# A change to a kernel

A Trainium2 kernel in raw Bass. Each change is traced through the code before it is run; then its result is given, and at the end why.

## The inputs

The reference program's inputs, by name, type and shape:

~~~text
x: float32 [8192, 64]
adj: int32 [8192, 8192]
L0_gnn_entity_embs: float32 [8192, 64]
L0_gnn_W: float32 [64, 64]
L0_gnn_a: float32 [128, 1]
L1_gnn_W: float32 [2, 64, 64]
L1_gnn_lin_w: float32 [2, 128, 32]
L1_gnn_lin_b: float32 [2, 32]
L1_gnn_attn: float32 [2, 32, 1]
L1_gnn_mlp_w: float32 [192, 64]
L1_gnn_mlp_b: float32 [64]
~~~

## The kernel

This version passes the check below. Parts that the changes do not touch are left out, as marked.

~~~python
from contextlib import ExitStack
import concourse.bass as bass
from concourse import mybir
ALU = mybir.AluOpType
ACT = mybir.ActivationFunctionType
F32 = mybir.dt.float32
BF16 = mybir.dt.bfloat16
FP8 = mybir.dt.float8e4
I32 = mybir.dt.int32
U8 = mybir.dt.uint8
ONE8 = 56
AX = mybir.AxisListType.X
P = 128
N = 8192
C = 64
HID = 32
CE = C + 1
NT = N // P
# ... lines 19 to 25 stand in the diff
NLAYER = 3
ALPHA = 0.2
# ... lines 28 to 54 stand in the diff
        at.setdefault(u * T_UNITS // UNITS, []).append(u)
    return at
UNIT_AT = unit_slots()
UNIT_AT_0 = {(u + 1) * T_UNITS // UNITS: [u] for u in range(UNITS)}
def build(nc, x, adj, ent, W0, a0, W12, lin_w, lin_b, attn, mlp_w, mlp_b, out):
    with ExitStack() as ctx:
        def sb(name, shape, dt=F32):
            return ctx.enter_context(nc.sbuf_tensor(name, shape, dt))
        def ps(name, shape, dt=F32):
            return ctx.enter_context(nc.psum_tensor(name, shape, dt))
        def sem(name):
            return ctx.enter_context(nc.semaphore(name))
        mask_d = nc.dram_tensor("mask_d", [NB, CH, P, RT * CW], U8).ap()
        uv_d = nc.dram_tensor("uv_d", [NLAYER, 2, N], F32).ap()
        xy_d = nc.dram_tensor("xy_d", [2, N, 2 * C], F32).ap()
        mask = sb("mask", [P, 2, CH, RT, CW], U8)
# ... lines 71 to 78 stand in the diff
        z = sb("z", [P, RT, C])
# ... lines 80 to 90 stand in the diff
        pw = sb("pw", [P, RT, CH])
        w4 = sb("w4", [P, RT])
        ns = sb("ns", [P, RT])
        nm = sb("nm", [P, RT])
# ... lines 95 to 97 left out
        mrow = sb("mrow", [3, 2, BI], BF16)
        rden = sb("rden", [P, RT])
        mom = sb("mom", [P, RT])
        mom2 = sb("mom2", [P, RT])
# ... lines 102 to 108 stand in the diff
        att = sb("att", [C, 2, HID])
        lbx = sb("lbx", [HID, 2, CE])
        attc = sb("attc", [HID, 2, 2])
        wld = xin[0:C, 0:NLAYER, 0:C]
        junk = sb("junk", [P, 2, CW], U8)
        ident = sb("ident", [P, P])
        identb = sb("identb", [P, P], BF16)
# ... lines 116 to 122 stand in the diff
        miscAb = miscA[:, :].bitcast(BF16)
        s_w = sem("weights_landed")
        s_zero = sem("memsets_done")
        s_const = sem("constants_done")
        s_wt = sem("w_turned")
# ... lines 128 to 138 stand in the diff
        s_fsum = sem("feature_sum_done")
        s_fsume = sem("feature_sum_out")
        s_start = sem("layer_start_done")
        s_stage = [sem(f"adjacency_landed{i}") for i in range(RT)]
        s_mask = sem("mask_unit_made")
        s_unit = sem("unit_minimum_done")
        s_mload = [sem(f"mask_loaded{i}") for i in range(2 * CH)]
# ... lines 146 to 154 stand in the diff
        s_startseq = sem("layer_start_steps")
        s_headseq = sem("head_steps")
        s_tailseq = [sem(f"tail_steps{l}") for l in range(NLAYER)]
# ... lines 158 to 163 stand in the diff
        s_ex = sem("tail_exp_done")
        s_mom = sem("variance_done")
# ... lines 166 to 169 left out
        s_om = sem("next_products")
        s_oe = sem("next_products_out")
# ... lines 172 to 174 left out
        s_rstd2 = sem("last_rstd_done")
        s_fin = sem("result_done")
# ... lines 177 to 184 stand in the diff
            body(2, 0, True, True)
            with eng.Fori(0, (NB - 4) // 2) as k:
                body(2 * k + 3, 1, True, True)
                body(2 * k + 4, 0, True, True)
            body(NB - 1, 1, False, True)
        adj_v = adj.rearrange("(b r p) (c w) -> b c r p w", r=RT, p=P, w=CW)
        x_v = x.rearrange("(b r p) c -> b p r c", r=RT, p=P)
        ent_v = ent.rearrange("(b r p) c -> b p r c", r=RT, p=P)
# ... lines 193 to 196 left out
        def _(sp):
            n_w = 0
            def w_load(dst, src):
                sp.dma_start(dst, src).then_inc(s_w, 16)
            sp.wait_ge(s_zero, 4)
            w_load(wld[:, 0, :], W0)
            w_load(wld[:, 1:3, :], W12.rearrange("l f g -> f l g"))
            w_load(wcat[0:C, 0:2, 0:C], W12.rearrange("l f g -> f l g"))
            w_load(wcat[0:C, :, C + 2:WC], mlp_w.rearrange("(l f) g -> f l g", l=NLAYER))
            w_load(wcat[C:CE, 0, C + 2:WC], mlp_b.rearrange("(o g) -> o g", o=1))
            with nc.allow_non_contiguous_dma(reason="a few hundred weights"):
# ... lines 208 to 210 left out
                for l in range(2):
                    w_load(att[:, l, :], attn[l].rearrange("h o -> o h").broadcast_to([C, HID]))
# ... lines 213 to 218 stand in the diff
            def xin_load(l, b):
                if l == 0:
                    sp.dma_start(xin[:, :, 0:C], x_v[b]).then_inc(s_xin, 16)
                else:
                    sp.dma_start(xin[:, :, :], xy_v[l - 1, b]).then_inc(s_xin, 16)
            def xin_free(l, b):
                if isinstance(b, int) and b == 0 and l != 1:
                    return
                if l < 2:
                    sp.wait_ge(s_x1, 16 * blk(l, b))
                else:
                    sp.wait_ge(s_mom2, b)
            def units(l, b, par):
                for u in range(UNITS):
                    c, r = divmod(u, RT)
                    if l == 0:
                        if not (isinstance(b, int) and b == 0 and c == 0):
                            sp.wait_ge(s_mask, blk(0, b) * UNITS + u - RT + 1)
                        sp.dma_start(stage[:, r, :], adj_v[b, c, r]).then_inc(s_stage[r], 16)
                        if r == RT - 1 and c > 0:
                            store(b, c - 1, par)
                    elif r == 0:
                        sp.dma_start(mask[:, par, c, :, :].rearrange("p r w -> p (r w)"),
# ... lines 242 to 244 left out
            def store(b, c, par):
                sp.wait_ge(s_mask, (b * CH + c + 1) * RT)
                sp.dma_start(mask_d[b, c], mask[:, par, c, :, :].rearrange("p r w -> p (r w)")).then_inc(
                    s_mst[par * CH + c], 16)
# ... lines 249 to 269 stand in the diff
                def body(b, par, head, tail):
                    if tail:
                        xin_free(l, b - 1)
# ... lines 273 to 290 stand in the diff
        def _(pool):
            for n, (m, v) in enumerate((
                    (wcat[:, :, :], 0.0), (wt[:, :, :], 0.0), (lbx[:, :, :], 0.0), (attc[:, :, :], 0.0),
                    (half[:, :], -0.5), (ones[:, :], 1.0), (ones3[:, :], 1.0), (ht[C:CE, :], 1.0),
                    (feat[:, :, :, C:CE], 1.0), (identb[:, :], 0.0), (nbig[:, :], 0.0), (ident[:, :], 0.0))):
                nc.gpsimd.memset(m, v).then_inc(s_zero, 1)
                pool.wait_ge(s_zero, n + 1)
# ... lines 298 to 314 stand in the diff
                    pool.wait_ge(s_mom2, b + 1)
                    nc.gpsimd.tensor_tensor(rstd[:, :], mom2[:, :], half[:, :], ALU.pow).then_inc(s_rstd2, 1)
                    pool.wait_ge(s_fin, b + 1)
                    nc.gpsimd.dma_start(out_v[b], pj[:, :, :]).then_inc(s_out, 16)
            for l in range(NLAYER):
                with pool.Fori(0, NB) as b:
                    tail(l, b)
        @block.scalar
        def _(act):
# ... lines 324 to 374 stand in the diff
                nc.scalar.activation(e[:, :, :], e[:, :, :], ACT.Exp).then_inc(s_ex, 1)
            def columns_out(l, b):
# ... lines 377 to 394 stand in the diff
                        elif not (isinstance(b, int) and b == 0 and l == 0):
                            act.wait_ge(s_y, blk(l, b))
# ... lines 397 to 407 stand in the diff
                if t == T_EXP:
                    tail_exp(l, b)
# ... lines 410 to 439 stand in the diff
            pe.wait_ge(s_const, 3)
            pe.wait_ge(s_w, 16 * 14)
            pe.wait_ge(s_setup, SEQ_SETUP)
            for l in range(NLAYER):
# ... lines 444 to 504 stand in the diff
                    for r in range(RT):
                        mm = nc.tensor.transpose(miscA[:, r * CE:(r + 1) * CE], acc_s[:, r * P:(r + 1) * P],
                                                 ident[0:CE, 0:CE])
                    mm.then_inc(s_gt, 1)
                if t == T_HT:
                    for r in range(RT):
# ... lines 511 to 517 stand in the diff
                                pe.wait_ge(s_oe, 4 * blk(l, b))
                        else:
                            pe.wait_ge(s_oe, 4 * blk(l, b) + 1)
                        for r in range(2):
                            mm = nc.tensor.matmul(miscB[:, r * WC:(r + 1) * WC],
# ... lines 523 to 537 stand in the diff
                    mm = nc.tensor.matmul(miscB[:, 0:CE], ones[:, :], feat[:, l % 2, j, :], start=(j == 0),
# ... lines 539 to 561 stand in the diff
        @block.vector
        def _(dve):
            dv = nc.vector
            def step(ins, seq, n):
                ins.then_inc(seq, 1)
                dve.wait_ge(seq, n)
            dve.wait_ge(s_w, 16 * 14)
            for l in range(2):
                for s in range(2):
# ... lines 571 to 582 stand in the diff
                if l > 0 and r == 0:
                    landed = 16 * ((b - par) // 2 + 1) if isinstance(b, int) else 8 * (b - par) + 16
                    dve.wait_ge(s_mload[par * CH + c], 16 * (l - 1) * (NB // 2) + landed)
                    dv.memset(st[:, 8 + c:9 + c], 0.0)
                dv.tensor_tensor_reduce(out=junk[:, u % 2, :], in0=mask[:, par, c, r, :], in1=vw[:, c * CW:(c + 1) * CW],
                                        scale=1.0, scalar=2.0, op0=ALU.add, op1=ALU.min,
                                        accum_out=pw[:, r, c:c + 1]).then_inc(s_unit, 1)
            def head(l, b, par):
                at = blk(l, b) * SEQ_HEAD
                dve.wait_ge(s_unit, (blk(l, b) + 1) * UNITS)
                step(dv.tensor_reduce(w4[:, :], pw[:, :, :], AX, ALU.min), s_headseq, at + 1)
                step(dv.tensor_scalar(emp[:, par, :], w4[:, :], 1.0, None, ALU.is_ge), s_headseq, at + 2)
                step(dv.scalar_tensor_tensor(ns[:, :], w4[:, :], st[:, 4:5], nuv[:, bass.ds(b * RT, RT)], ALU.mult,
# ... lines 596 to 602 stand in the diff
                step(dv.tensor_copy(parts[:, :, 0], nm[:, :]), s_headseq, at + 6)
                step(dv.tensor_tensor(r1[:, :], nm[:, :], parts[:, :, 0], ALU.subtract), s_headseq, at + 7)
                step(dv.tensor_copy(parts[:, :, 1], r1[:, :]), s_headseq, at + 8)
                step(dv.tensor_tensor(nm[:, :], r1[:, :], parts[:, :, 1], ALU.subtract), s_headseq, at + 9)
                dv.tensor_copy(parts[:, :, 2], nm[:, :]).then_inc(s_split, 1)
            def spread(a):
                return a.rearrange("p (r o) -> p r o", o=1).broadcast_to([P, RT, C])
            def row_sums_to_means(src, seq, at):
                step(dv.tensor_reduce(mom[:, :], src, AX, ALU.add), seq, at + 1)
                step(dv.tensor_scalar(mom[:, :], mom[:, :], 1.0 / C, None, ALU.mult), seq, at + 2)
            def variances(src):
                for r in range(RT):
                    ins = dv.tensor_tensor_reduce(out=z[:, r, :], in0=src[:, r, :], in1=src[:, r, :], scale=1.0 / C,
                                                  scalar=EPS, op0=ALU.mult, op1=ALU.add, accum_out=mom2[:, r:r + 1])
                return ins
            def tail_aggregate(l, b, par):
                seq, at = s_tailseq[l], b * SEQ_TAIL[l]
                dve.wait_ge(s_gt, blk(l, b) + 1)
                dve.wait_ge(s_fsume, l + 1)
                for r in range(RT):
                    ins = dv.scalar_tensor_tensor(g[:, r, :], fsum[:, :], emp[:, par, r:r + 1],
                                                  miscA[:, r * CE:(r + 1) * CE], ALU.mult, ALU.add)
                step(ins, seq, at + 1)
                step(dv.reciprocal(rden[:, :], g[:, :, C]), seq, at + 2)
                step(dv.tensor_tensor(z[:, :, :], g[:, :, 0:C], spread(rden[:, :]), ALU.mult), seq, at + 3)
                dve.wait_ge(s_xin, 16 * (blk(l, b) + 1))
                if l == 0:
                    step(dv.tensor_tensor(z[:, :, :], z[:, :, :], xin[:, :, 0:C], ALU.add), seq, at + 4)
                if not (l == 0 and isinstance(b, int) and b == 0):
                    dve.wait_ge(s_htt, blk(l, b))
                dv.tensor_scalar(hn[:, :, :], z[:, :, :], 0.0, -1.0, ALU.max, ALU.add)
                dv.tensor_scalar(e[:, :, :], z[:, :, :], 0.0, None, ALU.min).then_inc(s_ga, 1)
            def tail_features(l, b):
                seq, at = s_tailseq[l], b * SEQ_TAIL[l] + (4 if l == 0 else 3)
                dve.wait_ge(s_ex, blk(l, b) + 1)
                step(dv.tensor_tensor(hn[:, :, :], hn[:, :, :], e[:, :, :], ALU.add), seq, at + 1)
                if l == 0:
                    step(dv.tensor_tensor(hn[:, :, :], hn[:, :, :], xin[:, :, 0:C], ALU.add), seq, at + 2)
                    row_sums_to_means(hn[:, :, :], seq, at + 2)
                    step(dv.tensor_tensor(hn[:, :, :], hn[:, :, :], spread(mom[:, :]), ALU.subtract), seq, at + 5)
                    variances(hn).then_inc(s_mom, 1)
                else:
                    step(dv.tensor_scalar(z[:, :, :], xin[:, :, 0:C], ALPHA, None, ALU.mult), seq, at + 2)
                    dv.scalar_tensor_tensor(hn[:, :, :], hn[:, :, :], 1.0 - ALPHA, z[:, :, :], ALU.mult,
                                            ALU.add).then_inc(s_h, 1)
            def tail_norm(b):
                dve.wait_ge(s_rstd, b + 1)
                dv.tensor_tensor(hn[:, :, :], hn[:, :, :], spread(rstd[:, :]), ALU.mult).then_inc(s_h, 1)
            def tail_output(l, b):
                dve.wait_ge(s_oe, 4 * blk(l, b) + 2)
                yb = xin[:, :, C:2 * C]
                if l == 0:
                    dve.wait_ge(s_h, blk(l, b) + 1)
                    dv.tensor_copy(xin[:, :, 0:C], hn[:, :, :])
                    dv.tensor_tensor(yb, hn[:, :, :], pj[:, :, :], ALU.add).then_inc(s_y, 1)
                elif l == 1:
                    dv.tensor_tensor(yb, yb, pj[:, :, :], ALU.add).then_inc(s_y, 1)
                else:
                    seq, at = s_tailseq[l], b * SEQ_TAIL[l] + 5
                    step(dv.tensor_tensor(pj[:, :, :], yb, pj[:, :, :], ALU.add), seq, at + 1)
                    row_sums_to_means(pj[:, :, :], seq, at + 1)
                    step(dv.tensor_tensor(pj[:, :, :], pj[:, :, :], spread(mom[:, :]), ALU.subtract), seq, at + 4)
                    variances(pj).then_inc(s_mom2, 1)
            def tail_result(b):
                dve.wait_ge(s_rstd2, b + 1)
                dv.tensor_tensor(pj[:, :, :], pj[:, :, :], spread(rstd[:, :]), ALU.mult).then_inc(s_fin, 1)
            def tail_step(l, b, par, t):
                if t == T_A:
                    tail_aggregate(l, b, par)
                if t == T_B:
                    tail_features(l, b)
                if t == T_C and l == 0:
                    tail_norm(b)
                if t == T_Y:
# ... lines 677 to 689 stand in the diff
                dve.wait_ge(s_vb, 16 * (l + 1))
                step(dv.tensor_reduce(st[:, 0:1], vw[:, :], AX, ALU.max), s_startseq, at + 1)
                step(dv.tensor_reduce(st[:, 1:2], vw[:, :], AX, ALU.min), s_startseq, at + 2)
                step(dv.tensor_tensor(st[:, 2:3], st[:, 1:2], st[:, 0:1], ALU.subtract), s_startseq, at + 3)
                step(dv.tensor_scalar(st[:, 2:3], st[:, 2:3], 1.001, -1e-30, ALU.mult, ALU.add), s_startseq, at + 4)
                step(dv.reciprocal(st[:, 3:4], st[:, 2:3]), s_startseq, at + 5)
                step(dv.tensor_scalar(st[:, 4:5], st[:, 2:3], -1.0, None, ALU.mult), s_startseq, at + 6)
# ... lines 697 to 707 stand in the diff
                    if l * NB * UNITS + u > 1:
# ... lines 709 to 719 stand in the diff
                            if l == 0:
                                for u in range(UNITS + 1):
                                    if t == u * T_UNITS // UNITS:
# ... lines 723 to 726 left out
                                        else:
                                            dv.memset(st[:, 8:9], 0.0)
                                        if u > 0:
                                            unit_min(l, b + 1, 1 - par, u - 1)
                            else:
                                for u in UNIT_AT.get(t, []):
# ... lines 733 to 740 stand in the diff
def kernel(**inputs):
    import numpy as _np
# ... lines 743 to 755 left out
~~~

## The check

Each version is built for the chip and then run in the instruction-level simulator with its race detector on. The run must end, and the outputs must be finite and agree with the reference within bounds. A version can fail by a data race, a semaphore race, a deadlock, NaN or inf, wrong values, a read of memory that it has not written, or a refusal by the build. The simulator fills memory that was never written with NaN and refuses most reads of bytes that still belong to an earlier tile.

## Change 1, to the kernel above

~~~diff
--- before.py
+++ after.py
@@ -19,7 +19,6 @@
 BI = 512
 RT = BI // P
 NB = N // BI
-PAIRS = NT // 2
 CH = 4
 CW = N // CH
 UNITS = CH * RT
@@ -28,27 +27,32 @@
 BIG = 9.0e15
 EPS = 1e-5
 TS = 4
-ZS = 2
+ES = 4
+LAG = 2
+ON_ACT = (frozenset(j for j in range(NT) if j % 5 in (1, 3)), frozenset(), frozenset())
 WC = 2 * C + 2
 SEQ_SETUP = 4
-SEQ_START = 8
+SEQ_PREP = 4
+SEQ_START = 10
 SEQ_HEAD = 9
 SEQ_TAIL = (9, 5, 9)
-T_EVAC = 3
-T_TURN = 4
-T_A = 5
-T_EXP = 7
-T_B = 8
-T_C = 10
-T_HT = 12
-T_HTE = 13
-T_OUT = 14
-T_OUTE = 15
-T_Y = 17
-T_D = 19
-T_UNITS = 24
-T_HEAD = 25
-T_HEADT = 27
+T_EVAC = 6
+T_TURN = 8
+T_A = 10
+T_EXP = 14
+T_B = 17
+T_C = 20
+T_HT = 24
+T_HTE = 26
+T_OUT = 28
+T_OUTE = 30
+T_Y = 35
+T_D = 39
+T_UNITS = 48
+T_HEAD = 50
+T_HEADT = 53
+T_ROWS = 55
+T_UA = 58
 def unit_slots():
     at = {}
     for u in range(UNITS):
@@ -71,8 +75,10 @@
         stage = sb("stage", [P, RT, CW], I32)
         vw = sb("vw", [P, N])
         feat = sb("feat", [P, 2, NT, CE])
-        score = sb("score", [P, TS, 2, BI])
+        prob = sb("prob", [P, TS, BI])
         ub = sb("ub", [P, 2, BI])
+        cb = sb("cb", [P, 2, BI])
+        ua = sb("ua", [P, 2, BI])
         xin = sb("xin", [P, RT, 2 * C])
         acc_s = sb("acc_s", [CE, BI])
         g = sb("g", [P, RT, CE])
@@ -80,11 +86,13 @@
         e = sb("e", [P, RT, C])
         hn = sb("hn", [P, RT, C])
         ht = sb("ht", [CE, BI])
-        uvrow = sb("uvrow", [2, BI])
+        uvrow = sb("uvrow", [2 * RT, P])
+        uvrow0 = z[0:NT, :, :].rearrange("t r c -> t (r c)").rearrange("t (s p) -> t s p", s=2)
+        vu = sb("vu", [P, 2, RT])
         pj = sb("pj", [P, RT, C])
-        v8col = sb("v8col", [P, 2, NT])
-        v2col = sb("v2col", [P, 2, NT])
-        ucol = sb("ucol", [P, 2, NT])
+        v8col = sb("v8col", [P, NT])
+        v2col = sb("v2col", [P, NT])
+        vucol = sb("vucol", [P, 2, 2, NT])
         nuv = sb("nuv", [P, NT])
         st = sb("st", [P, 16])
         fsum = sb("fsum", [P, CE])
@@ -102,7 +110,8 @@
         half = sb("half", [P, RT])
         rstd = sb("rstd", [P, RT])
         wcat = sb("wcat", [CE, NLAYER, WC])
-        wuv0 = sb("wuv0", [CE, 2])
+        w0row = sb("w0row", [P, 2, C])
+        q0 = e[0:C, :, :].rearrange("f r c -> f (r c)").rearrange("f (s p) -> f s p", s=2)
         wt = sb("wt", [C, NLAYER, CE])
         q = sb("q", [C, NLAYER, 2])
         lin = sb("lin", [C, 2, 2, HID])
@@ -116,7 +125,7 @@
         nbig = sb("nbig", [P, P], BF16)
         ones = sb("ones", [P, P])
         ones3 = sb("ones3", [3, P], BF16)
-        zps = ps("zps", [P, ZS, 2, BI])
+        eps = ps("eps", [P, ES, BI])
         acc = ps("acc", [P, 2, BI])
         miscA = ps("miscA", [P, BI])
         miscB = ps("miscB", [P, BI])
@@ -128,11 +137,13 @@
         s_wte = sem("w_turned_out")
         s_wuv = sem("wuv_done")
         s_wcat = sem("wcat_done")
-        s_pin = [sem("prep_ent_landed"), sem("prep_x_landed")]
-        s_ptr = sem("prep_turned")
+        s_x0 = sem("x_landed")
+        s_q0 = sem("a_spread")
+        s_w0 = sem("w0row_done")
+        s_w0e = sem("w0row_out")
+        s_prep = sem("prep_steps")
+        s_pt = sem("prep_turned")
         s_pte = sem("prep_turned_out")
-        s_pmm = sem("prep_products")
-        s_pout = sem("prep_products_out")
         s_feat0 = sem("entity_features_landed")
         s_vb = sem("v_rows_landed")
         s_uvst = sem("uv_rows_stored")
@@ -146,9 +157,10 @@
         s_mst = [sem(f"mask_stored{i}") for i in range(2 * CH)]
         s_ub = [sem("ub_landed0"), sem("ub_landed1")]
         s_xin = sem("xin_landed")
-        s_z = sem("z_built")
-        s_lr = sem("leaky_done")
-        s_add = sem("scores_done")
+        s_prime = sem("banks_primed")
+        s_fill = sem("scores_started_by_dve")
+        s_filla = sem("scores_started_by_act")
+        s_z = sem("scores_masked")
         s_p = sem("probs_done")
         s_main = sem("probs_used")
         s_setup = sem("setup_steps")
@@ -158,6 +170,9 @@
         s_split = sem("maxima_split")
         s_mt = sem("maxima_turned")
         s_mte = sem("maxima_rows_out")
+        s_cb = sem("maxima_spread")
+        s_cbe = sem("maxima_spread_out")
+        s_ua = sem("ua_done")
         s_acce = sem("sums_out")
         s_gt = sem("sums_turned")
         s_ga = sem("tail_a_done")
@@ -177,8 +192,15 @@
         s_out = sem("result_stored")
         def blk(l, b):
             return l * NB + b
-        def pair(l, b, t):
-            return (l * NB + b) * PAIRS + t
+        def tile(l, b, j):
+            return (l * NB + b) * NT + j
+        def started(l, b, j, on_act):
+            def some(k, n):
+                return sum((i in ON_ACT[k]) == on_act for i in range(n))
+            return NB * sum(some(k, NT) for k in range(l)) + b * some(l, NT) + some(l, j + 1)
+        def ub_count(l, b, par):
+            in_layer = 16 * ((b - par) // 2 + 1) if isinstance(b, int) else 8 * (b - par) + 16
+            return 16 * l * (NB // 2) + in_layer
         def blocks(eng, body):
             body(0, 0, True, False)
             body(1, 1, True, True)
@@ -213,6 +235,7 @@
                     w_load(lbx[:, l, C:CE], lin_b[l].rearrange("(h o) -> h o", o=1))
                     w_load(attc[:, l, 1:2], attn[l])
             sp.dma_start(feat[:, 0, :, 0:C], ent.rearrange("(t p) c -> p t c", p=P)).then_inc(s_feat0, 16)
+            sp.dma_start(feat[:, 1, :, 0:C], x.rearrange("(t p) c -> p t c", p=P)).then_inc(s_x0, 16)
             def ub_load(l, b, par):
                 sp.dma_start(ub[:, par, :], uv_d[l, 1:2, bass.ds(b * BI, BI)].broadcast_to([P, BI])).then_inc(
                     s_ub[par], 16)
@@ -249,21 +272,14 @@
             for l in range(NLAYER):
                 if l == 0:
                     units(0, 0, 0)
-                    def rows(b):
-                        for s, (dst, src) in enumerate(((g[:, :, 0:C], ent_v), (z[:, :, :], x_v))):
-                            sp.dma_start(dst, src[b]).then_inc(s_pin[s], 16)
-                    rows(0)
-                    with sp.Fori(1, NB) as b:
-                        sp.wait_ge(s_ptr, 2 * b)
-                        rows(b)
-                    sp.wait_ge(s_uvst, 16 * 2 * NB)
+                    sp.wait_ge(s_uvst, 32)
                 else:
-                    sp.wait_ge(s_z, pair(l, 0, 0))
+                    sp.wait_ge(s_z, tile(l, 0, 0))
                     if l == 1:
                         for i in range(2 * CH):
                             sp.wait_ge(s_mst[i], 16 * NB // 2)
                     units(l, 0, 0)
-                    sp.wait_ge(s_uvst, 16 * (2 * NB + NB * l))
+                    sp.wait_ge(s_uvst, 32 * (1 + NB * l))
                     sp.wait_ge(s_x1, 16 * NB * l)
                 sp.dma_start(vw[:, :], uv_d[l, 0:1, :].broadcast_to([P, N])).then_inc(s_vb, 16)
                 ub_load(l, 0, 0)
@@ -273,18 +289,16 @@
                         xin_load(l, b - 1)
                     if head:
                         first = isinstance(b, int) and b == 0
-                        if l > 0 and not first:
-                            sp.wait_ge(s_z, pair(l, b, 0))
+                        if not (l == 0 and first):
+                            sp.wait_ge(s_z, tile(l, b, 0))
+                        ub_load(l, b + 1, 1 - par)
                         units(l, b + 1, 1 - par)
-                        if not (l == 0 and first):
-                            sp.wait_ge(s_lr, pair(l, b, 0))
-                        ub_load(l, b + 1, 1 - par)
                 blocks(sp, body)
                 xin_free(l, NB - 1)
                 xin_load(l, NB - 1)
             for i in range(2 * CH):
                 sp.wait_ge(s_mst[i], 16 * NB // 2)
-            sp.wait_ge(s_uvst, 16 * 4 * NB)
+            sp.wait_ge(s_uvst, 32 * (1 + 2 * NB))
             sp.wait_ge(s_x1, 16 * 2 * NB)
             sp.wait_ge(s_out, 16 * NB)
         @block.gpsimd
@@ -298,17 +312,19 @@
             for m, v in ((ident, 1.0), (identb, 1.0), (nbig, -BIG)):
                 nc.gpsimd.affine_select(out=m[:, :], in_=m[:, :], compare_op=ALU.not_equal, fill=v, base=0,
                                         pattern=[[-1, P]], channel_multiplier=1).then_inc(s_const, 1)
-            with pool.Fori(0, NB) as b:
-                for s in range(2):
-                    pool.wait_ge(s_pout, 2 * b + s + 1)
-                    nc.gpsimd.dma_start(uv_d[0, s:s + 1, bass.ds(b * BI, BI)], score[0:1, 0, s, :]).then_inc(s_uvst, 16)
+            for s in range(2):
+                pool.wait_ge(s_pte, s + 1)
+                nc.gpsimd.dma_start(uv_d[0, s].rearrange("(t p) -> t p", p=P), uvrow0[:, s, :]).then_inc(s_uvst, 16)
             def tail(l, b):
                 if l == 0:
                     pool.wait_ge(s_mom, blk(l, b) + 1)
                     nc.gpsimd.tensor_tensor(rstd[:, :], mom2[:, :], half[:, :], ALU.pow).then_inc(s_rstd, 1)
                 if l < 2:
                     pool.wait_ge(s_oe, 4 * blk(l, b) + 4)
-                    nc.gpsimd.dma_start(uv_d[l + 1, :, bass.ds(b * BI, BI)], uvrow[:, :]).then_inc(s_uvst, 16)
+                    for s in range(2):
+                        nc.gpsimd.dma_start(
+                            uv_d[l + 1, s, bass.ds(b * BI, BI)].rearrange("(r p) -> r p", p=P),
+                            uvrow[s * RT:(s + 1) * RT, :]).then_inc(s_uvst, 16)
                     pool.wait_ge(s_y, blk(l, b) + 1)
                     nc.gpsimd.dma_start(xy_v[l, b], xin[:, :, :]).then_inc(s_x1, 16)
                 else:
@@ -324,51 +340,32 @@
             for l in range(NLAYER):
                 act.wait_ge(s_wt, l + 1)
                 nc.scalar.activation(wt[:, l, 0:C], miscA[0:C, 0:C], ACT.Copy).then_inc(s_wte, 1)
-            for l in range(NLAYER):
-                act.wait_ge(s_wuv, l + 1)
-                dst = wuv0[:, :] if l == 0 else wcat[:, l - 1, C:C + 2]
-                nc.scalar.activation(dst, miscA[0:CE, 0:2], ACT.Copy).then_inc(s_wcat, 1)
-            def first_scores(b):
-                for s in range(2):
-                    act.wait_ge(s_ptr, 2 * b + s + 1)
-                    nc.scalar.activation(ht[0:C, :], miscA[0:C, :], ACT.Copy).then_inc(s_pte, 1)
-                    act.wait_ge(s_pmm, 2 * b + s + 1)
-                    if s == 0:
-                        nc.scalar.activation(v8col[:, 0, bass.ds(b * RT, RT)], miscA[:, 0:RT], ACT.Copy,
-                                             scale=1.0 - ALPHA)
-                        nc.scalar.activation(v2col[:, 0, bass.ds(b * RT, RT)], miscA[:, 0:RT], ACT.Copy,
-                                             scale=ALPHA)
-                    else:
-                        nc.scalar.activation(ucol[:, 0, bass.ds(b * RT, RT)], miscA[:, 0:RT], ACT.Copy)
-                    if not (isinstance(b, int) and b == 0):
-                        act.wait_ge(s_uvst, 32 * b)
-                    nc.scalar.activation(score[0:1, 0, s, :], miscB[0:1, :], ACT.Copy).then_inc(s_pout, 1)
-            first_scores(0)
-            with act.Fori(1, NB) as b:
-                first_scores(b)
-            def leaky(l, b, t, par):
-                g_ = pair(l, b, t)
-                if not (l == 0 and isinstance(b, int) and b == 0 and t < TS):
-                    act.wait_ge(s_main, g_ - TS + 1)
-                if t == 0:
+            for l in range(1, NLAYER):
+                act.wait_ge(s_wuv, l)
+                nc.scalar.activation(wcat[:, l - 1, C:C + 2], miscA[0:CE, 0:2], ACT.Copy).then_inc(s_wcat, 1)
+            act.wait_ge(s_w0, 1)
+            nc.scalar.activation(w0row[:, :, :], miscB[:, 0:2 * C].rearrange("p (s c) -> p s c", s=2),
+                                 ACT.Copy).then_inc(s_w0e, 1)
+            for s in range(2):
+                act.wait_ge(s_pt, s + 1)
+                nc.scalar.activation(uvrow0[:, s, :], miscA[0:NT, s * P:(s + 1) * P], ACT.Copy).then_inc(s_pte, 1)
+            def start_scores(l, b, j, par):
+                if not (l == 0 and isinstance(b, int) and b == 0 and j < ES):
+                    act.wait_ge(s_p, tile(l, b, j) - ES + 1)
+                elif j == min(ON_ACT[l]):
+                    act.wait_ge(s_prime, 1)
+                if j == min(ON_ACT[l]):
                     act.wait_ge(s_ub[par], ub_count(l, b, par))
-                for jj in range(2):
-                    j = 2 * t + jj
-                    ins = nc.scalar.activation(score[:, t % TS, jj, :], ub[:, par, :], ACT.Relu,
-                                               bias=v8col[:, l % 2, j:j + 1], scale=1.0 - ALPHA)
-                ins.then_inc(s_lr, 1)
-            def ub_count(l, b, par):
-                return 16 * (l * (NB // 2)) + (16 * ((b - par) // 2 + 1) if isinstance(b, int) else
-                                               8 * (b - par) + 16)
-            def probs(l, b, t):
-                act.wait_ge(s_add, pair(l, b, t) + 1)
-                for jj in range(2):
-                    j = 2 * t + jj
-                    sc = score[:, t % TS, jj, :]
-                    ins = nc.scalar.activation(sc, sc, ACT.Exp, bias=v2col[:, l % 2, j:j + 1])
-                ins.then_inc(s_p, 1)
+                nc.scalar.activation(eps[:, j % ES, :], ub[:, par, :], ACT.Relu, bias=v8col[:, j:j + 1],
+                                     scale=1.0 - ALPHA).then_inc(s_filla, 1)
+            def probs(l, b, j):
+                if not (l == 0 and isinstance(b, int) and b == 0 and j < TS):
+                    act.wait_ge(s_main, tile(l, b, j) - TS + 1)
+                act.wait_ge(s_z, tile(l, b, j) + 1)
+                nc.scalar.activation(prob[:, j % TS, :], eps[:, j % ES, :], ACT.Exp,
+                                     bias=v2col[:, j:j + 1]).then_inc(s_p, 1)
             def sums_out(l, b, par):
-                act.wait_ge(s_main, pair(l, b, PAIRS))
+                act.wait_ge(s_main, tile(l, b, NT))
                 nc.scalar.activation(acc_s[:, :], acc[0:CE, par, :], ACT.Copy).then_inc(s_acce, 1)
             def tail_exp(l, b):
                 act.wait_ge(s_ga, blk(l, b) + 1)
@@ -377,18 +374,16 @@
                 act.wait_ge(s_htt, blk(l, b) + 1)
                 nc.scalar.activation(ht[0:C, :], miscA[0:C, :], ACT.Copy).then_inc(s_hte, 1)
             def products_out(l, b, i):
-                n = 4 * blk(l, b) + i + 1
-                act.wait_ge(s_om, n)
+                act.wait_ge(s_om, 4 * blk(l, b) + i + 1)
                 if i < 2:
                     v = miscB[:, 0:2 * WC].rearrange("p (r w) -> p r w", w=WC)
                     if l < 2:
                         d = (l + 1) % 2
                         nc.scalar.activation(feat[:, d, bass.ds(b * RT + 2 * i, 2), 0:C], v[:, :, 0:C], ACT.Copy)
-                        nc.scalar.activation(v8col[:, d, bass.ds(b * RT + 2 * i, 2)], v[:, :, C], ACT.Copy,
-                                             scale=1.0 - ALPHA)
-                        nc.scalar.activation(v2col[:, d, bass.ds(b * RT + 2 * i, 2)], v[:, :, C], ACT.Copy,
-                                             scale=ALPHA)
-                        nc.scalar.activation(ucol[:, d, bass.ds(b * RT + 2 * i, 2)], v[:, :, C + 1], ACT.Copy)
+                        nc.scalar.activation(vucol[:, d, :, bass.ds(b * RT + 2 * i, 2)].rearrange("p s r -> p r s"),
+                                             v[:, :, C:C + 2], ACT.Copy)
+                        nc.scalar.activation(vu[:, :, 2 * i:2 * i + 2].rearrange("p s r -> p r s"),
+                                             v[:, :, C:C + 2], ACT.Copy)
                     if i == 0:
                         if l == 2 and not (isinstance(b, int) and b == 0):
                             act.wait_ge(s_out, 16 * b)
@@ -397,11 +392,14 @@
                     nc.scalar.activation(pj[:, 2 * i:2 * i + 2, :], v[:, :, C + 2:WC], ACT.Copy).then_inc(
                         s_oe, 3 if l == 2 and i == 1 else 1)
                 elif l < 2:
-                    act.wait_ge(s_uvst, 16 * (2 * NB + blk(l, b)))
-                    nc.scalar.activation(uvrow[:, :], miscB[0:2, :], ACT.Copy).then_inc(s_oe, 2)
+                    act.wait_ge(s_uvst, 32 * (1 + blk(l, b)))
+                    nc.scalar.activation(uvrow[:, :], miscB[0:2 * RT, 0:P], ACT.Copy).then_inc(s_oe, 2)
             def maxima_out(l, b, par):
                 act.wait_ge(s_mt, blk(l, b) + 1)
                 nc.scalar.activation(mrow[:, par, :], miscAb[0:3, 0:BI], ACT.Copy).then_inc(s_mte, 1)
+            def rows_out(l, b, par):
+                act.wait_ge(s_cb, blk(l, b) + 1)
+                nc.scalar.activation(cb[:, par, :], miscA[:, :], ACT.Copy).then_inc(s_cbe, 1)
             def tail_step(l, b, par, t):
                 if t == T_EVAC:
                     sums_out(l, b, par)
@@ -410,30 +408,30 @@
                 if t == T_HTE:
                     columns_out(l, b)
                 for i in range(3 if l < 2 else 2):
-                    if t == T_OUTE + i:
+                    if t == T_OUTE + 2 * i:
                         products_out(l, b, i)
             for l in range(NLAYER):
                 act.wait_ge(s_fsum, l + 1)
                 nc.scalar.activation(fsum[:, :], miscB[:, 0:CE], ACT.Copy).then_inc(s_fsume, 1)
                 maxima_out(l, 0, 0)
-                leaky(l, 0, 0, 0)
+                rows_out(l, 0, 0)
                 def body(b, par, head, tail):
-                    for t in range(PAIRS):
+                    for t in range(NT):
+                        if t in ON_ACT[l]:
+                            start_scores(l, b, t, par)
                         if t > 0:
                             probs(l, b, t - 1)
                         elif tail:
-                            probs(l, b - 1, PAIRS - 1)
+                            probs(l, b - 1, NT - 1)
                         if tail:
                             tail_step(l, b - 1, 1 - par, t)
                         if head and t == T_HEADT:
                             maxima_out(l, b + 1, 1 - par)
-                        if t + 1 < PAIRS:
-                            leaky(l, b, t + 1, par)
-                        elif head:
-                            leaky(l, b + 1, 0, 1 - par)
+                        if head and t == T_ROWS:
+                            rows_out(l, b + 1, 1 - par)
                 blocks(act, body)
-                probs(l, NB - 1, PAIRS - 1)
-                for t in range(PAIRS):
+                probs(l, NB - 1, NT - 1)
+                for t in range(NT):
                     tail_step(l, NB - 1, 1, t)
         @block.tensor
         def _(pe):
@@ -444,61 +442,53 @@
                 if l:
                     pe.wait_ge(s_wte, l)
                 nc.tensor.transpose(miscA[0:C, 0:C], wld[:, l, :], ident[0:C, 0:C]).then_inc(s_wt, 1)
+            for i in range(ES):
+                for r in range(RT):
+                    mm = nc.tensor.matmul(eps[:, i, r * P:(r + 1) * P], identb[:, :], identb[:, :], start=(r == 0),
+                                          stop=(r == RT - 1), skip_group_check=True)
+            mm.then_inc(s_prime, 1)
             pe.wait_ge(s_wte, NLAYER)
-            for l in range(NLAYER):
-                if l:
-                    pe.wait_ge(s_wcat, l)
-                mm = nc.tensor.matmul(miscA[0:CE, 0:2], wt[:, l, :], q[:, l, :], start=True, stop=(l == 0))
-                if l:
-                    mm = nc.tensor.matmul(miscA[0:CE, 0:2], lbx[:, l - 1, :], attc[:, l - 1, :], start=False,
-                                          stop=True)
-                mm.then_inc(s_wuv, 1)
-            pe.wait_ge(s_wcat, NLAYER)
-            for b in range(NB):
-                for s in range(2):
-                    src = g if s == 0 else z
-                    if b or s:
-                        pe.wait_ge(s_pout, 2 * b + s)
-                    pe.wait_ge(s_pin[s], 16 * b + 16)
-                    for r in range(RT):
-                        mm = nc.tensor.transpose(miscA[0:C, r * P:(r + 1) * P], src[:, r, 0:C], ident[:, :])
-                    mm.then_inc(s_ptr, 1)
-                    pe.wait_ge(s_pte, 2 * b + s + 1)
-                    for r in range(RT):
-                        nc.tensor.matmul(miscA[:, r:r + 1], ht[:, r * P:(r + 1) * P], wuv0[:, s:s + 1],
-                                         start=True, stop=True)
-                    nc.tensor.matmul(miscB[0:1, :], wuv0[:, s:s + 1], ht[:, :], start=True,
-                                     stop=True).then_inc(s_pmm, 1)
-            def build_z(l, b, t, par):
-                g_ = pair(l, b, t)
-                if not (l == 0 and isinstance(b, int) and b == 0 and t < ZS):
-                    pe.wait_ge(s_add, g_ - ZS + 1)
-                if t == 0:
-                    pe.wait_ge(s_mte, blk(l, b) + 1)
-                for jj in range(2):
-                    j = 2 * t + jj
-                    zt = zps[:, t % ZS, jj, :]
-                    c, o = divmod(j * P, CW)
-                    nc.tensor.matmul(zt, ones3[:, :], mrow[:, par, :], start=True, stop=False)
-                    for r in range(RT):
-                        mm = nc.tensor.matmul(zt[:, r * P:(r + 1) * P], mask[:, par, c, r, o:o + P].bitcast(FP8), nbig[:, :],
-                                              start=False, stop=(r == RT - 1))
+            for l in range(1, NLAYER):
+                if l > 1:
+                    pe.wait_ge(s_wcat, l - 1)
+                nc.tensor.matmul(miscA[0:CE, 0:2], wt[:, l, :], q[:, l, :], start=True, stop=False)
+                nc.tensor.matmul(miscA[0:CE, 0:2], lbx[:, l - 1, :], attc[:, l - 1, :], start=False,
+                                 stop=True).then_inc(s_wuv, 1)
+            pe.wait_ge(s_q0, 1)
+            for s in range(2):
+                mm = nc.tensor.matmul(miscB[:, s * C:(s + 1) * C], q0[:, s, :], wt[:, 0, 0:C], start=True, stop=True)
+            mm.then_inc(s_w0, 1)
+            pe.wait_ge(s_wcat, 2)
+            for s in range(2):
+                pe.wait_ge(s_prep, SEQ_PREP)
+                nc.tensor.transpose(miscA[0:NT, s * P:(s + 1) * P], vucol[:, 0, s, :], ident[:, :]).then_inc(s_pt, 1)
+            def mask_scores(l, b, j, par):
+                on_act = j in ON_ACT[l]
+                pe.wait_ge(s_filla if on_act else s_fill, started(l, b, j, on_act))
+                et = eps[:, j % ES, :]
+                c, o = divmod(j * P, CW)
+                if on_act:
+                    nc.tensor.matmul(et, ones3[:, :], mrow[:, par, :], start=False, stop=False,
+                                     skip_group_check=True)
+                for r in range(RT):
+                    mm = nc.tensor.matmul(et[:, r * P:(r + 1) * P], mask[:, par, c, r, o:o + P].bitcast(FP8),
+                                          nbig[:, :], start=False, stop=(r == RT - 1), skip_group_check=True)
                 mm.then_inc(s_z, 1)
-            def main(l, b, t, par):
-                pe.wait_ge(s_p, pair(l, b, t) + 1)
-                if t == 0:
+            def main(l, b, j, par):
+                pe.wait_ge(s_p, tile(l, b, j) + 1)
+                if j == 0:
                     if not (l == 0 and isinstance(b, int) and b < 2):
                         pe.wait_ge(s_acce, blk(l, b) - 1)
-                for jj in range(2):
-                    j = 2 * t + jj
-                    mm = nc.tensor.matmul(acc[0:CE, par, :], feat[:, l % 2, j, :], score[:, t % TS, jj, :],
-                                          start=(j == 0), stop=(j == NT - 1))
-                mm.then_inc(s_main, 1)
+                nc.tensor.matmul(acc[0:CE, par, :], feat[:, l % 2, j, :], prob[:, j % TS, :],
+                                 start=(j == 0), stop=(j == NT - 1)).then_inc(s_main, 1)
             def turn_maxima(l, b):
                 pe.wait_ge(s_split, blk(l, b) + 1)
                 for r in range(RT):
                     mm = nc.tensor.transpose(miscAb[0:3, r * P:(r + 1) * P], parts[:, r, 0:3], identb[:, :])
                 mm.then_inc(s_mt, 1)
+            def spread_maxima(l, b, par):
+                pe.wait_ge(s_mte, blk(l, b) + 1)
+                nc.tensor.matmul(miscA[:, :], ones3[:, :], mrow[:, par, :], start=True, stop=True).then_inc(s_cb, 1)
             def tail_step(l, b, t):
                 if t == T_TURN:
                     pe.wait_ge(s_acce, blk(l, b) + 1)
@@ -511,7 +501,7 @@
                         mm = nc.tensor.transpose(miscA[0:C, r * P:(r + 1) * P], hn[:, r, :], ident[:, :])
                     mm.then_inc(s_htt, 1)
                 for i in range(2):
-                    if t == T_OUT + i:
+                    if t == T_OUT + 2 * i:
                         if i == 0:
                             pe.wait_ge(s_hte, blk(l, b) + 1)
                             if not (l == 0 and isinstance(b, int) and b == 0):
@@ -523,15 +513,14 @@
                                                   ht[:, (2 * i + r) * P:(2 * i + r + 1) * P], wcat[:, l, :],
                                                   start=True, stop=True)
                         mm.then_inc(s_om, 3 if l == 2 and i == 1 else 1)
-                if t == T_OUT + 2 and l < 2:
+                if t == T_OUT + 4 and l < 2:
                     pe.wait_ge(s_oe, 4 * blk(l, b) + 2)
-                    if True:
-                        nc.tensor.matmul(miscB[0:2, :], wcat[:, l, C:C + 2], ht[:, :], start=True,
-                                         stop=True).then_inc(s_om, 2)
+                    nc.tensor.transpose(miscB[0:2 * RT, 0:P], vu[:, :, :].rearrange("p s r -> p (s r)"),
+                                        ident[:, :]).then_inc(s_om, 2)
             for l in range(NLAYER):
                 if l == 0:
                     pe.wait_ge(s_feat0, 16)
-                    pe.wait_ge(s_pout, 2 * NB)
+                    pe.wait_ge(s_w0e, 1)
                 else:
                     pe.wait_ge(s_oe, 4 * blk(l, 0))
                 for j in range(NT):
@@ -539,23 +528,26 @@
                                           stop=(j == NT - 1))
                 mm.then_inc(s_fsum, 1)
                 turn_maxima(l, 0)
+                spread_maxima(l, 0, 0)
                 def body(b, par, head, tail):
-                    for t in range(PAIRS):
+                    for t in range(NT):
                         if tail and t == T_HT:
                             pe.wait_ge(s_h, blk(l, b))
-                        build_z(l, b, t, par)
-                        if t >= 2:
-                            main(l, b, t - 2, par)
+                        mask_scores(l, b, t, par)
+                        if t >= LAG:
+                            main(l, b, t - LAG, par)
                         elif tail:
-                            main(l, b - 1, PAIRS - 2 + t, 1 - par)
+                            main(l, b - 1, NT - LAG + t, 1 - par)
                         if tail:
                             tail_step(l, b - 1, t)
                         if head and t == T_HEADT:
                             turn_maxima(l, b + 1)
+                        if head and t == T_ROWS:
+                            spread_maxima(l, b + 1, 1 - par)
                 blocks(pe, body)
-                main(l, NB - 1, PAIRS - 2, 1)
-                main(l, NB - 1, PAIRS - 1, 1)
-                for t in range(PAIRS):
+                for t in range(NT - LAG, NT):
+                    main(l, NB - 1, t, 1)
+                for t in range(NT):
                     if t == T_HT:
                         pe.wait_ge(s_h, blk(l, NB))
                     tail_step(l, NB - 1, t)
@@ -571,12 +563,16 @@
                     dv.tensor_tensor_reduce(out=acc_s[0:C, (2 * l + s) * HID:(2 * l + s + 1) * HID], in0=lin[:, l, s, :], in1=att[:, l, :], scale=1.0,
                                             scalar=0.0, op0=ALU.mult, op1=ALU.add,
                                             accum_out=q[:, l + 1, 1 - s:2 - s]).then_inc(s_setup, 1)
+            dve.wait_ge(s_zero, 12)
+            for s in range(2):
+                ins = dv.tensor_scalar(q0[:, s, :], ones[0:C, :], q[:, 0, s:s + 1], None, ALU.mult)
+            ins.then_inc(s_q0, 1)
             def make_mask(b, par, u):
                 c, r = divmod(u, RT)
                 dve.wait_ge(s_stage[r], 16 * (b * CH + c + 1))
                 if not (isinstance(b, int) and b < 2) and r == 0:
                     dve.wait_ge(s_mst[par * CH + c], 8 * (b - par))
-                    dve.wait_ge(s_z, pair(0, b - 1, 0))
+                    dve.wait_ge(s_z, tile(0, b - 1, 0))
                 dv.tensor_scalar(mask[:, par, c, r, :], stage[:, r, :], 0, ONE8, ALU.is_le, ALU.mult).then_inc(s_mask, 1)
             def unit_min(l, b, par, u):
                 c, r = divmod(u, RT)
@@ -596,7 +592,7 @@
                                              ALU.add), s_headseq, at + 3)
                 step(dv.scalar_tensor_tensor(nm[:, :], ns[:, :], ALPHA, ns[:, :], ALU.mult, ALU.min),
                      s_headseq, at + 4)
-                step(dv.scalar_tensor_tensor(nm[:, :], ucol[:, l % 2, bass.ds(b * RT, RT)], ALPHA, nm[:, :],
+                step(dv.scalar_tensor_tensor(nm[:, :], vucol[:, l % 2, 1, bass.ds(b * RT, RT)], ALPHA, nm[:, :],
                                              ALU.mult, ALU.add), s_headseq, at + 5)
                 if not (l == 0 and isinstance(b, int) and b == 0):
                     dve.wait_ge(s_mt, blk(l, b))
@@ -677,13 +673,34 @@
                     tail_output(l, b)
                 if t == T_D and l == 2:
                     tail_result(b)
-            def add(l, b, t):
-                dve.wait_ge(s_z, pair(l, b, t) + 1)
-                dve.wait_ge(s_lr, pair(l, b, t) + 1)
-                sc = score[:, t % TS, :, :]
-                dv.tensor_tensor(sc, sc, zps[:, t % ZS, :, :], ALU.add).then_inc(s_add, 1)
+            def start_scores(l, b, j, par):
+                if not (l == 0 and isinstance(b, int) and b == 0 and j < ES):
+                    dve.wait_ge(s_p, tile(l, b, j) - ES + 1)
+                elif j == 0:
+                    dve.wait_ge(s_prime, 1)
+                dv.scalar_tensor_tensor(eps[:, j % ES, :], ua[:, par, :], v8col[:, j:j + 1], cb[:, par, :],
+                                        ALU.add, ALU.max).then_inc(s_fill, 1)
+            def add_u(l, b, par):
+                dve.wait_ge(s_cbe, blk(l, b) + 1)
+                dve.wait_ge(s_ub[par], ub_count(l, b, par))
+                dv.scalar_tensor_tensor(ua[:, par, :], ub[:, par, :], 1.0 - ALPHA, cb[:, par, :], ALU.mult,
+                                        ALU.add).then_inc(s_ua, 1)
             for l in range(NLAYER):
                 if l == 0:
+                    dve.wait_ge(s_w0e, 1)
+                    dve.wait_ge(s_feat0, 16)
+                    for s in range(2):
+                        if s == 1:
+                            dve.wait_ge(s_x0, 16)
+                        w = w0row[:, s, :].rearrange("p (o c) -> p o c", o=1).broadcast_to([P, NT // 4, C])
+                        for k in range(4):
+                            pr = vw[:, k * (NT // 4) * C:(k + 1) * (NT // 4) * C].rearrange(
+                                "p (t c) -> p t c", c=C)
+                            src = feat[:, s, k * (NT // 4):(k + 1) * (NT // 4), 0:C]
+                            ins = dv.tensor_tensor(pr, src, w, ALU.mult)
+                        step(ins, s_prep, 2 * s + 1)
+                        step(dv.tensor_reduce(vucol[:, 0, s, :], vw[:, 0:NT * C].rearrange("p (t c) -> p t c", c=C),
+                                              AX, ALU.add), s_prep, 2 * s + 2)
                     for u in range(UNITS):
                         make_mask(0, 0, u)
                 at = SEQ_START * l
@@ -697,11 +714,15 @@
                 step(dv.tensor_scalar(vw[:, :], vw[:, :], st[:, 0:1], st[:, 3:4], ALU.subtract, ALU.mult),
                      s_startseq, at + 7)
                 if l == 0:
-                    dve.wait_ge(s_pout, 2 * NB)
+                    dve.wait_ge(s_prep, SEQ_PREP)
                 else:
                     dve.wait_ge(s_oe, 4 * blk(l, 0))
-                step(dv.tensor_scalar(nuv[:, :], ucol[:, l % 2, :], st[:, 0:1], -1.0, ALU.add, ALU.mult),
+                step(dv.tensor_scalar(nuv[:, :], vucol[:, l % 2, 1, :], st[:, 0:1], -1.0, ALU.add, ALU.mult),
                      s_startseq, at + 8)
+                step(dv.tensor_scalar(v8col[:, :], vucol[:, l % 2, 0, :], 1.0 - ALPHA, None, ALU.mult),
+                     s_startseq, at + 9)
+                step(dv.tensor_scalar(v2col[:, :], vucol[:, l % 2, 0, :], ALPHA, None, ALU.mult),
+                     s_startseq, at + 10)
                 if l == 0:
                     dve.wait_ge(s_mask, UNITS)
                 for u in range(UNITS):
@@ -709,11 +730,15 @@
                         dve.wait_ge(s_unit, blk(l, 0) * UNITS + u - 1)
                     unit_min(l, 0, 0, u)
                 head(l, 0, 0)
+                add_u(l, 0, 0)
                 def body(b, par, head_, tail_):
-                    for t in range(PAIRS):
+                    for t in range(NT):
                         for u in (UNIT_AT_0 if l == 0 else UNIT_AT).get(t, []) if head_ else []:
                             dve.wait_ge(s_unit, blk(l, b + 1) * UNITS + u - 1)
-                        add(l, b, t)
+                        if t == 0:
+                            dve.wait_ge(s_ua, blk(l, b) + 1)
+                        if t not in ON_ACT[l]:
+                            start_scores(l, b, t, par)
                         if tail_:
                             tail_step(l, b - 1, 1 - par, t)
                         if head_:
@@ -733,8 +758,10 @@
                                     unit_min(l, b + 1, 1 - par, u)
                             if t == T_HEAD:
                                 head(l, b + 1, 1 - par)
+                            if t == T_UA:
+                                add_u(l, b + 1, 1 - par)
                 blocks(dve, body)
-                for t in range(PAIRS):
+                for t in range(NT):
                     tail_step(l, NB - 1, 1, t)
 _INS = ["x", "adj", "L0_gnn_entity_embs", "L0_gnn_W", "L0_gnn_a", "L1_gnn_W", "L1_gnn_lin_w", "L1_gnn_lin_b",
         "L1_gnn_attn", "L1_gnn_mlp_w", "L1_gnn_mlp_b"]
~~~

### Trace

1. The hunks, in order.
- Constants: `PAIRS`, `ZS` go; `ES = 4`, `LAG = 2`, `ON_ACT`, `SEQ_PREP = 4`, `SEQ_START = 10`; `T_*` rescaled to 64 steps.
- SBUF: `score` becomes `prob`; new `cb`, `ua`, `vu`, `vucol`, `w0row`; `uvrow` is [8, 128]; `uvrow0` aliases `z`, `q0` aliases `e`; `v8col`, `v2col` lose their parity.
- PSUM: `zps` becomes `eps` [128, 4, 512].
- Semaphores: new `s_x0`, `s_q0`, `s_w0`, `s_w0e`, `s_prep`, `s_pt`, `s_prime`, `s_fill`, `s_filla`, `s_cb`, `s_cbe`, `s_ua`; helpers `tile`, `started`.
- SP: `x` goes into `feat[:, 1]`; `rows` goes; `s_uvst` counts change; `ub_load` moves behind `s_z`.
- Pool: two `uv_d` stores per trip.
- ACT: `w0row` and `uvrow0` copies, `start_scores`, `rows_out`.
- PE: priming of `eps`, `w0row` products, two `vucol` transposes, `mask_scores`, `spread_maxima`, a `vu` transpose.
- DVE: `q0`, preparation in `vw`, `start_scores`, `add_u`, two more start steps.

2. Space and shapes. PSUM takes 4 (`eps`) + 2 (`acc`) + `miscA` + `miscB` = 8 banks. In SBUF `score` at 16 KiB gives way to 8 + 4 + 4 KiB; `uvrow` loses 1536 B, and `w0row` adds 512 B. `z` and `e` have 4 × 64 = 256 columns, which is 2 × 128 for both aliases. DVE's `start_scores` has two SBUF inputs from partition 0 and an fp32 PSUM output, all legal.

3. `q0` and `w0row`. DVE waits `s_w` 224 and `s_zero` 12 before reading `ones` and `q[:, 0]`; the load of `q[:, 0]` is in lines left out. PE waits `s_wte` 3 and `s_q0` 1, then writes `miscB[:, 0:64]` and `[:, 64:128]`, with `s_w0` on the last matmul only. ACT's read waits `s_w0` 1, so both writes are over. The feature sum reuses `miscB` behind `pe.wait_ge(s_w0e, 1)`.

4. DVE preparation. It waits `s_w0e`, `s_feat0` and, for s = 1, `s_x0`. `s_prep` runs 1 (products), 2 (reduce), 3, 4, matching `SEQ_PREP`. Can the `vw` broadcast load overwrite the scratch early? It stands behind `s_uvst` 32, which needs `s_pte` 2, `s_pt` 2 and `s_prep` 4. That chain orders it.

5. The two `vucol` transposes. PE runs:
`pe.wait_ge(s_prep, SEQ_PREP)`, then `nc.tensor.transpose(miscA[0:NT, s * P:(s + 1) * P], vucol[:, 0, s, :], ident[:, :]).then_inc(s_pt, 1)`.
ACT runs `act.wait_ge(s_pt, s + 1)`, then copies `miscA[0:NT, s * P:(s + 1) * P]` and increments `s_pte`.
- s = 0: PE writes partitions 0–63, columns 0–127; `s_pt` = 1.
- ACT is then free to read partitions 0–63, columns 0–127.
- s = 1: PE's only wait is `s_prep` ≥ 4, already met; it writes partitions 0–63, columns 128–255.

`miscA` is [128, 512] fp32, one 2 KiB bank, and both accesses cover quadrants 0 and 1. Does any wait separate ACT's first read from PE's second write? ACT waits for 1, not 2. PE no longer waits on `s_pte` at all: the removed block carried `s_pout`, `s_pin` and `pe.wait_ge(s_pte, 2 * b + s + 1)`, and the only remaining user is Pool. The Trainium skill, page "PSUM — Partial Sum Buffer", states that a TensorE write and a ScalarE read on one bank and quadrant collide even on disjoint columns, and that guarding must go by bank and quadrant. The pair is unordered on every schedule: a PSUM bank conflict in the setup.

6. Neighbours on `miscA`. The first transpose follows `pe.wait_ge(s_wcat, 2)`, so ACT's `wcat` reads are over. `turn_maxima(0, 0)` waits `s_split`, which follows `s_vb`, `s_uvst` 32 and `s_pte` 2. The same chain frees `z` from `uvrow0` before the tails.

7. Written-bits of `eps`. Per bank, r = 0 starts the group and clears the bits; r = 0 to 3 then write all 512 columns and set them. The same skill page says engine writes leave the bits alone and a later matmul without the start flag adds where the bit is set. No later matmul on `eps` has `start=True`, so the masks add onto the seed. DVE (j = 0) and ACT (j = 1) both wait `s_prime`. The seed `max(ua + v8, cb)` with `ua = 0.8·ub + cb` equals `cb + relu(0.8u + 0.8v)`, the old sum.

8. The score ring, layer 0, block 0. `ON_ACT` holds 1, 3, 6, 8, …, 61, 63: 26 tiles on ACT, 38 on DVE. PE waits `s_fill` 1 at j = 0, `s_filla` 1 at j = 1, `s_fill` 2 at j = 2. Tile 4 reuses bank 0 after `s_p` ≥ 1. `probs(4)` waits `s_main` 1 and `s_z` 5. Block 1, tile 0 waits `s_p` 61, and PE waits `s_fill` 39. The last tile, 3071, waits `s_p` 3068, and its `probs` stands after `blocks`. Each bank passes filler, PE, ACT in turn.

9. Single `v8col`, `v2col`. DVE rewrites them after `s_oe` 4·blk(l, 0), which ACT raises after its last `probs`. ACT's first read follows `maxima_out`, whose `s_mt` hangs on `s_split`, issued after steps 9 and 10 of the start sequence.

10. `ub`, `cb`, `ua`. `ub[1 - par]` reloads after `s_z` = tile(l, b, 0), when every fill of block b − 1 is done. `rows_out` at t = 55 waits `s_cb`, raised after PE's wait on this block's fills, so the old `cb` is no longer read. `add_u` waits `s_cbe` and `s_ub`; t = 0 waits `s_ua`. `spread_maxima` writes `miscA` after `s_mte`; the next write, at `T_TURN` = 8, waits `s_acce`, raised by ACT later in its strict FIFO queue than `rows_out`.

11. `s_uvst`. It reaches 32 after setup and gains 32 per block, ending at 32 × 33 = 1056, as SP expects. ACT waits 32·(1 + blk) before refilling `uvrow`, so only one pair is in flight and every wait takes the whole pair. The `vu` transpose waits `s_oe` 4·blk + 2, and its rows (s r) match `uvrow[s * RT:(s + 1) * RT]`.

12. Cycles. PE at t = 30 and 32 waits for ACT's steps 30 and 32; these need masks 29 and 31 and `s_om` from PE's steps 28 and 30, all issued earlier. PE at 24 needs DVE's step 20 in layer 0 and step 17 in layers 1 and 2; PE at 53 needs `head` at 50; DVE at 58 needs ACT's step 55. Each dependency points backward in step order or to work already issued.

13. Weighing. The counts, the seeded accumulation and the ring order all close. One fault stands, in step 5: ACT's read of `miscA[0:64, 0:128]` against PE's write of `miscA[0:64, 128:256]`. It comes in the setup, before any main loop, and lacks ordering on every schedule. The bytes are disjoint, so a pass remains possible if the detector compares bytes only. The forecast is a PSUM bank conflict reported as a data race.

Verdict before the run: it fails with a data race (chance of passing: 25 in 100).

### Result

The version failed with a data race.

~~~text
PsumBankConflict: PSUM bank conflict (core 0): Activation READ(miscA) and the earlier PE WRITE(miscA) both use PSUM bank 6, partitions 0-31, and nothing orders them: the earlier instruction is PE instruction #27 and engine Activation is only synchronized with PE instructions through #26.
Prior Instruction I-6249 :  PE Matmult wait:S[prep_steps]>=4 out=[dt.float32@miscA_set+128:[[512, 64], [1, 128]]] in=[dt.float32@ident_set:[[128, 128], [1, 128]], dt.float32@vucol_set+64:[[256, 128], [1, 64]]] start_tensor_calc=True stop_tensor_calc=True is_transpose=True tile_size=(128, 64) tile_position=(0, 0)  update:S[prep_turned]++1
Current Instruction I-994 : ACT Activation wait:S[prep_turned]>=1 out=[dt.float32@z_set:[[256, 64], [1, 128]]] in=[dt.float32@miscA_set:[[512, 64], [1, 128]], 0, 1, 0] func=ActivationFunctionType.Copy  update:S[prep_turned_out]++1
~~~

## Trying a fix

Step 5 found this: PE instruction #27 is the s = 1 transpose (`miscA_set+128`, `vucol_set+64`), and I-994 is ACT's s = 0 copy behind `prep_turned` >= 1, which covers PE only through #26. Both copies must wait for count 2; other printed reads of `miscA` or `miscB` are ordered.

~~~diff
--- before.py
+++ after.py
@@ -348,5 +348,5 @@
                                  ACT.Copy).then_inc(s_w0e, 1)
             for s in range(2):
-                act.wait_ge(s_pt, s + 1)
+                act.wait_ge(s_pt, 2)
                 nc.scalar.activation(uvrow0[:, s, :], miscA[0:NT, s * P:(s + 1) * P], ACT.Copy).then_inc(s_pte, 1)
             def start_scores(l, b, j, par):
~~~

With the wait at 2, both transposes have completed before either ACT copy reads the bank. PE needs nothing from `s_pte` between them, so no cycle arises, and its next write of `miscA` follows `s_split`, which hangs on both copies. No count or space changes. The remaining risk is a second fault in the seeded `eps` accumulation or the rescaled tails, which the run had not reached. Chance of passing: 80 in 100.

The patched version passed the check.

The pass confirms that `act.wait_ge(s_pt, 2)` orders both transposes before either copy, and that no other fault in the setup, the seeded accumulation or the tails fails this check; the patched version was not run on a chip. The patch cures the fault. It gives up only the overlap of the first copy with the second transpose, which was the hazard itself. A PE wait on `s_pte` 1 before the second transpose would also order the pair.

## Why change 1 failed

The deciding rule comes from the Trainium skill, page "PSUM — Partial Sum Buffer": a TensorE write and a ScalarE read on one bank and quadrant collide even on disjoint columns. A chip would be harmed when the two overlap: a collision error and likely wrong data read (not run on a chip). Before the change, `s_ptr`, `s_pte`, `s_pmm` and `s_pout` made the two engines alternate on `miscA`.

The trace in hindsight. Step 5 decided it, and the result settles the doubt in step 13: for two engines in PSUM the detector judges by bank and partitions, not by bytes.

One statement holds only in part. Step 10 names `T_TURN` = 8 as the next write to `miscA` after `spread_maxima`, which is true of the call at t = 55. After the layer-start call `spread_maxima(l, 0, 0)`, block 0 has no tail, so the next write is `turn_maxima(l, 1)` at t = 53. It waits `s_split`, which DVE raises after the `s_cbe` wait in `add_u(l, 0, 0)`.

Step 3 rested on left-out lines for the load of `q[:, 0]` and said so. The trace named no second fault. The patched version differs from the failing one in a single wait, so its pass is consistent with the counts of steps 7 to 12; it settles nothing about the chip.

To carry over. When a loop has PE write column slices of one PSUM bank and increments a semaphore per slice, check whether the reader of the first slice can run beside the write of the next. If both touch the same 32-partition quadrant, the pair has to be ordered or parted: for example, the reader waits for the last write, by its count or by a single increment placed there, or PE waits for the reader between writes, or the slices go to different banks. The same holds for any two of PE, ACT and DVE on one bank and quadrant, with or without a loop.
